# A change to a kernel

A Trainium2 kernel in raw Bass. Each change is traced through the code before it is run; then its result is given, and at the end why.

## The inputs

From the reference program:

~~~python
kernel_name = 'mk_early_fusion_d1_tok_img1024_r4_94aa29'
~~~

The reference program's inputs, by name, type and shape:

~~~text
x: float32 [8, 3, 128, 128]
txt: float32 [8, 77, 256]
L0_tok_Wp: float32 [256, 768]
L0_tok_b: float32 [256]
L0_attn_q_w1: float32 [256, 256]
L0_attn_q_b1: float32 [256]
L0_attn_q_w2: float32 [256, 256]
L0_attn_q_b2: float32 [256]
L0_attn_k_w1: float32 [256, 256]
L0_attn_k_b1: float32 [256]
L0_attn_k_w2: float32 [256, 256]
L0_attn_k_b2: float32 [256]
L0_attn_v_w: float32 [256, 256]
L0_attn_v_b: float32 [256]
L0_attn_g_w: float32 [256, 256]
L0_attn_g_b: float32 [256]
L0_attn_p_w: float32 [256, 256]
L0_attn_p_b: float32 [256]
L0_ffn_Wg: float32 [256, 8]
L0_ffn_W1: float32 [8, 256, 352]
L0_ffn_W2: float32 [8, 256, 352]
L0_ffn_W3: float32 [8, 352, 256]
L0_ffn_Ws1: float32 [256, 704]
L0_ffn_Ws2: float32 [256, 704]
L0_ffn_Ws3: float32 [704, 256]
~~~

## The kernel

This version passes the check below. Parts that the changes do not touch are left out, as marked.

~~~python
from contextlib import ExitStack
import concourse.bass as bass
from concourse import mybir
F32 = mybir.dt.float32
F32R = mybir.dt.float32r
U32 = mybir.dt.uint32
ALU = mybir.AluOpType
ACT = mybir.ActivationFunctionType
AX_X = mybir.AxisListType.X
P = 128
B, CH, IMG = 8, 3, 128
PATCH = 16
NP = (IMG // PATCH) ** 2
NT = 77
N = NP + NT
T = B * N
C = 256
KC = C // P
PD = CH * PATCH * PATCH
KP = PD // P
HEADS, HD = 16, 16
SCALE = float(HD) ** -0.5
EPS = 1e-5
E = 8
H = 352
HS = 704
KH = -(-H // P)
# ... lines 28 to 33 stand in the diff
XS = 8
TF = -(-T // P)
LAST = T - (TF - 1) * P
SLOTS = (2 * T + E * (P - 1)) // P
ROW = C + 4
NOBODY = 4096.0
# ... lines 40 to 42 left out
def fused_layer(nc, x, txt, Wp, tok_b, q_w1, q_b1, q_w2, q_b2, k_w1, k_b1, k_w2, k_b2, v_w, v_b,
                g_w, g_b, p_w, p_b, Wg, W1, W2, W3, Ws1, Ws2, Ws3, pos, out):
    h_dram = nc.dram_tensor("h_dram", [T, C], F32, kind="Internal").ap()
    mix_dram = nc.dram_tensor("mix_dram", [B, HEADS * N * HD], F32, kind="Internal").ap()
    slot_dram = nc.dram_tensor("slot_dram", [SLOTS * P, ROW], F32, kind="Internal").ap()
    out2d = out.rearrange("b t c -> (b t) c")
    with ExitStack() as ctx:
        at = [-(-nc.sbuf_base // 32) * 32]
        def place(name, shape, dt=F32, where=None):
            size = 4
            for n in shape[1:]:
                size *= n
            size = -(-size // 32) * 32
            off = at[0] if where is None else where[0]
            t = nc.alloc_sbuf_tensor_at(name, shape, dt, offset=off)
            if where is None:
                at[0] += size
            else:
                where[0] += size
                assert where[0] <= where[1], (name, where)
            return t
        def sem(name):
            return ctx.enter_context(nc.semaphore(name))
        e0 = at[0]
        w12 = place("w12", [P, E, KC, 2 * H])
        w3 = place("w3", [P, E, KH, C])
        under = [e0, at[0]]
        xst = place("xst", [P, CH, PATCH * IMG // 2], where=under)
        xrs = place("xrs", [P, CH, PATCH * IMG // 2], where=under)
        wpn = place("wpn", [P, KC, PD], where=under)
# ... lines 73 to 85 stand in the diff
        ws12 = place("ws12", [P, KC, 2 * HS], where=over)
        x2T = place("x2T", [P, KC, T], where=over)
        sil = place("sil", [P, 2, SW], where=over)
        lg = place("lg", [P, TF, E], where=over)
        lg2 = place("lg2", [P, TF, E], where=over)
        eq = place("eq", [P, TF, E], where=over)
        oh1 = place("oh1", [P, TF, E], where=over)
        oh2 = place("oh2", [P, TF, E], where=over)
        both = place("both", [P, TF, E], where=over)
        assert over[0] >= a0 + E * KH * C * 4
        xn2 = place("xn2", [P, TF, ROW], where=over)
        m1 = place("m1", [P, TF], where=over)
        m2 = place("m2", [P, TF], where=over)
        mx1 = place("mx1", [P, TF], where=over)
        mx2 = place("mx2", [P, TF], where=over)
        dif = place("dif", [P, TF], where=over)
        ex = place("ex", [P, TF], where=over)
        exs = place("exs", [P, TF], where=over)
        cnt = place("cnt", [P, E], where=over)
        cmpt = place("cmpt", [P, E, TF], where=over)
        ntl = place("ntl", [P, E], where=over)
        cume = place("cume", [P, E, E], where=over)
        base = place("base", [P, E], where=over)
        upto = place("upto", [P, E], where=over)
        g0 = at[0]
# ... lines 111 to 123 stand in the diff
        xn = place("xn", [P, TA, C])
        hI = place("hI", [P, TI, C])
        tx = place("tx", [P, B, C])
        over = [n0, at[0]]
# ... lines 128 to 135 stand in the diff
        tokb = place("tokb", [P, C])
        hsT = place("hsT", [P, NCH, KS, SW], where=[hs0, at[0]])
        assert hs0 + KS * SW * 4 <= w0
        over = [hs0, at[0]]
        sl_xTh = place("sl_xTh", [P, 2, C], F32R, where=over)
        sl_xTl = place("sl_xTl", [P, 2, C], F32R, where=over)
        assert over[0] <= hs0 + KS * SW * 4
        sl_s = place("sl_s", [P, 2, H], where=over)
        sl_h = place("sl_h", [P, 2, H], where=over)
        sl_hTh = place("sl_hTh", [P, 2, KH * P], F32R, where=over)
        sl_hTl = place("sl_hTl", [P, 2, KH * P], F32R, where=over)
        sl_y = place("sl_y", [P, 2, C], where=over)
        sl_x = place("sl_x", [P, 2, C])
        xsT = place("xsT", [P, 2, C])
        ident = place("ident", [P, P])
        ones = place("ones", [P, P])
        before = place("before", [P, P])
# ... lines 153 to 156 left out
        cb = place("cb", [P, 3, KC])
# ... lines 158 to 182 left out
        assert at[0] <= nc.sbuf_usable_end, at[0]
        ps = ctx.enter_context(nc.psum_tensor("ps", [P, 8, 512], F32))
        ld_wp, ld_x, ld_tx, ld_wn = sem("ld_wp"), sem("ld_x"), sem("ld_tx"), sem("ld_wn")
        ld_b, ld_ws, ld_we = sem("ld_b"), sem("ld_ws"), sem("ld_we")
        ld_xs = [sem(f"ld_xs{i}") for i in range(TF)]
        ld_hb = sem("ld_hb")
        ld_tail = sem("ld_tail")
        h_out, slot_zero = sem("h_out"), sem("slot_zero")
        mix_out = [sem(f"mix_out{b}") for b in range(B)]
        slot_out, out_init = sem("slot_out"), sem("out_init")
        sl_ld = [sem(f"sl_ld{i}") for i in range(2)]
        sl_add = sem("sl_add")
        k_set, k_ready, k_empty, w3_z = sem("k_set"), sem("k_ready"), sem("k_empty"), sem("w3_z")
# ... lines 196 to 204 stand in the diff
        hb_r, xs_t, xs_c, y_p, h2_r, st2, mv2, sd2, rs2_r, n2, n2_t, n2_c, r_l, lg_r, lg_z = (
            sem(n) for n in ("hb_r", "xs_t", "xs_c", "y_p", "h2_r", "st2", "mv2", "sd2", "rs2_r", "n2",
                             "n2_t", "n2_c", "r_l", "lg_r", "lg_z"))
        rt, rt_both, rt_pre, rt_dif, rt_ex, rt_done, rt_row = (
            sem(n) for n in ("rt", "rt_both", "rt_pre", "rt_dif", "rt_ex", "rt_done", "rt_row"))
        we_h, we_l = sem("we_h"), sem("we_l")
        s_up, s_sil, s_h, s_dn, s_o = (sem(n) for n in ("s_up", "s_sil", "s_h", "s_dn", "s_o"))
        sl_tx, sl_xh, sl_xl, sl_a, sl_b, sl_si, sl_hr, sl_th, sl_hh, sl_hl, sl_yp, sl_yr, sl_d, sl_g = (
            sem(n) for n in ("sl_tx", "sl_xh", "sl_xl", "sl_a", "sl_b", "sl_si", "sl_hr", "sl_th", "sl_hh", "sl_hl",
                             "sl_yp", "sl_yr", "sl_d", "sl_g"))
        block = ctx.enter_context(nc.Block())
        def cols(u):
            if u < TI:
                return P, slice(u * P, (u + 1) * P)
            return NT, slice(B * NP + (u - TI) * NT, B * NP + (u - TI + 1) * NT)
        def tile_of(gp, j):
            return gp if j == 0 else TI + 2 * gp + j - 1
        def last_batch(i):
            return (i * P + rows_of(i) - 1) // N
        def by_row(t, c):
            return t[:, c, :].rearrange("p (r w k) -> p w r k", w=8, k=PATCH)
        def by_patch(t, c):
# ... lines 227 to 232 stand in the diff
        GROUPS = [(2 * k, 2 * k + 1) for k in range(TF // 2)] + [(TF - 1,)]
        TURN2 = (5, 6)
        RANKS = P
        SPLIT0 = len(UPS) - E
        EARLY = 2 * (TI - 1)
# ... lines 238 to 243 stand in the diff
            n = rows_of(i)
            for b in range((i * P) // N, last_batch(i) + 1):
                q.wait_ge(mix_out[b], 32)
            if i >= XS:
                q.wait_ge(xs_t, i - XS + 1)
            q.dma_start(xs[0:n, i % XS, :], mix_rows[i * P:i * P + n, :]).then_inc(ld_xs[i], 16)
        def load_x(q, hf):
            for b in range(B):
# ... lines 252 to 254 left out
        def _(sp_):
            load_x(sp_, 0)
            sp_.dma_start(tx[0:NT, :, :], txt.rearrange("b t c -> t b c")).then_inc(ld_tx, 16)
            for n, w in enumerate((q_w1, k_w1, v_w, g_w, q_w2, k_w2, p_w)):
                sp_.dma_start(wnat[:, n, :, :], w.rearrange("(k p) c -> p k c", p=P)).then_inc(ld_wn, 16)
            sp_.dma_start(wg[:, :, :], Wg.rearrange("(k p) e -> p k e", p=P)).then_inc(ld_wn, 16)
            hv = h_dram.rearrange("(b t) c -> b t c", t=N)
            sp_.dma_start(hv[:, NP:N, :].rearrange("b t c -> b (t c)"), txt.rearrange("b t c -> b (t c)")).then_inc(h_out, 16)
            for i in range(TI):
                sp_.wait_ge(hi_r, i + 1)
                for j in range(2):
                    sp_.dma_start(hv[2 * i + j, 0:NP, :], hI[j * NP:(j + 1) * NP, i, :]).then_inc(h_out, 16)
            sp_.wait_ge(xn_t, 6)
            sp_.wait_ge(h_out, 16 * (1 + B))
            full = HS // P
            sp_.dma_start(ws3[:, 0:full, :], Ws3[0:full * P, :].rearrange("(k p) c -> p k c", p=P)).then_inc(ld_ws, 16)
            sp_.dma_start(ws3[0:HS - full * P, full, :], Ws3[full * P:HS, :]).then_inc(ld_ws, 16)
            sp_.wait_ge(xn_t, 6)
            sp_.dma_start(hb[:, 0:TF - 1, :], h_dram[0:(TF - 1) * P, :].rearrange("(i p) c -> p i c", p=P)).then_inc(ld_hb, 16)
# ... lines 274 to 285 stand in the diff
                v = mix_dram[b].rearrange("(h d n) -> d h n", h=HEADS, n=HD)
                r = (b % 2) * NP
                if b == B - 2:
# ... lines 289 to 294 stand in the diff
                while b % 2 and loaded < TF and last_batch(loaded) <= b:
                    load_rows(sp_, loaded, mix_rows)
                    loaded += 1
            for i in range(TF):
                sp_.wait_ge(s_o, i + 1)
                sp_.dma_start(out2d[i * P:i * P + rows_of(i), :], hb[0:rows_of(i), i, :]).then_inc(out_init, 16)
                if i == 4:
                    sp_.wait_ge(slot_out, 2 * TF * 16)
                    for s in range(2):
                        sp_.dma_start(sl_x[:, s, :], slot_dram[s * P:(s + 1) * P, 0:C]).then_inc(sl_ld[s], 16)
                    sp_.dma_start(tail[:, :, :], slot_dram[:, C:ROW].rearrange("(s p) c -> p s c", p=P)).then_inc(ld_tail, 16)
            def slot_load(s, j):
                sp_.wait_ge(sl_tx, s - 1)
                sp_.dma_start(sl_x[:, j, :], slot_dram[bass.ds(s * P, P), 0:C]).then_inc(sl_ld[j], 16)
            with sp_.Fori(1, SLOTS // 2) as i:
# ... lines 310 to 312 left out
            sp_.wait_ge(out_init, TF * 16)
            sp_.wait_ge(sl_add, SLOTS * 16)
        @block.gpsimd
        def _(pool):
            pool.memset(ident[:, :], 0.0).then_inc(k_set, 1)
# ... lines 318 to 325 left out
            pool.affine_select(out=ident[:, :], in_=ident[:, :], compare_op=ALU.not_equal, fill=1.0, base=0,
# ... lines 327 to 330 left out
                               pattern=[[1, P]], channel_multiplier=-1).then_inc(k_ready, 1)
            pool.affine_select(out=e_lt[:, :, :], in_=e_lt[:, :, :], compare_op=ALU.is_gt, fill=0.0, base=0,
                               pattern=[[1, E], [-1, E]], channel_multiplier=0).then_inc(k_ready, 1)
            bl = blocks[:, :, :].rearrange("p k (b n) -> p (k b) n", n=HD)
            pool.affine_select(out=bl, in_=bl, compare_op=ALU.is_ge, fill=0.0, base=0,
                               pattern=[[0, KC], [-HD, P // HD], [0, HD]], channel_multiplier=1).then_inc(k_set, 1)
# ... lines 337 to 342 stand in the diff
            pool.iota(tile_at[:, :], pattern=[[P, TF]], base=0, channel_multiplier=0, **io).then_inc(k_ready, 1)
            pool.iota(slot_no[:, :], pattern=[[1, SLOTS]], base=0, channel_multiplier=0, **io).then_inc(k_ready, 1)
            pool.iota(tok_no[:, :], pattern=[[P, TF]], base=0, channel_multiplier=1, **io).then_inc(k_ready, 1)
            row = lambda a: a.partition_broadcast(P)
            for j in range(2):
                pool.dma_start(posb[j * NP:(j + 1) * NP, :], pos).then_inc(ld_b, 16)
            pool.dma_start(tokb[:, :], row(tok_b)).then_inc(ld_b, 16)
            for n, w in enumerate((q_b1, k_b1, v_b)):
                pool.dma_start(cb[:, n, :], w.rearrange("(k p) -> p k", p=P), allow_slow_non_contiguous=True).then_inc(ld_b, 16)
            pool.dma_start(gb[:, :], row(g_b)).then_inc(ld_b, 16)
# ... lines 353 to 364 stand in the diff
            pool.wait_ge(ld_b, 16 * BIASES)
# ... lines 366 to 371 stand in the diff
                n = rows_of(i)
                for j in range(2):
                    pool.indirect_dma_start(
                        out=slot_dram, out_offset=bass.IndirectOffsetOnAxis(ap=posu[0:n, j, i:i + 1], axis=0),
                        in_=xn2[0:n, i, :], in_offset=None).then_inc(slot_out, 16)
            pool.wait_ge(out_init, TF * 16)
            pool.wait_ge(sl_g, 2)
            for s in range(SLOTS):
# ... lines 380 to 382 left out
                pool.indirect_dma_start(
                    out=out2d, out_offset=bass.IndirectOffsetOnAxis(ap=idx[:, s:s + 1], axis=0),
                    in_=sl_y[:, s % 2, :], in_offset=None, bounds_check=T - 1, oob_is_err=False,
# ... lines 386 to 388 left out
        def _(act):
            act.dma_start(wpn[:, :, :], Wp.rearrange("(k p) d -> p k d", p=P)).then_inc(ld_wp, 16)
            load_x(act, 1)
            for f in range(3):
                act.wait_ge(wp_t, f + 1)
                act.activation(wpT[:, 2 * f:2 * f + 2, :], ps[:, f, :].rearrange("p (a c) -> p a c", a=2), ACT.Copy).then_inc(wp_c, 1)
            act.wait_ge(ld_x, 32 * B)
            act.activation(by_patch(xrs, 1), by_row(xst, 1), ACT.Copy).then_inc(xr_a, 1)
            act.wait_ge(k_ready, CONSTS)
            act.wait_ge(mv_r, B)
# ... lines 399 to 412 stand in the diff
                r, _c = cols(tile_of(v // 3, v % 3))
                act.wait_ge(sp_y, v + 1)
                if v >= 3:
                    act.wait_ge(sp_q, v - 2)
                act.activation(spa[0:r, v % 3, :], spy[0:r, v % 3, :], ACT.Abs).then_inc(sp_a, 1)
                act.wait_ge(sp_a, v + 1)
                act.activation(spa[0:r, v % 3, :], spa[0:r, v % 3, :], ACT.Exp, scale=-1.0).then_inc(sp_e, 1)
                act.wait_ge(sp_e, v + 1)
                act.activation(spa[0:r, v % 3, :], spa[0:r, v % 3, :], ACT.Ln, bias=1.0).then_inc(sp_l, 1)
            def mix_copy(k):
# ... lines 423 to 425 left out
                n = len(GROUPS[k])
                act.activation(xsT[:, 0:n, :], ps[:, 6, 0:n * C].rearrange("p (a c) -> p a c", c=C), ACT.Copy).then_inc(xs_c, 1)
            for n, (c, w, m) in enumerate(P1):
                if n == 0:
                    act.wait_ge(ld_b, 16 * BIASES)
                if n == len(P1) // NCH:
# ... lines 432 to 439 stand in the diff
            for u in range(TA):
                act.wait_ge(pg_b, u + 1)
                r, _c = cols(u)
                act.activation(g[0:r, u, :], g[0:r, u, :], ACT.Gelu).then_inc(pg_c, 1)
            act.preload_act_table_set("natural_log_exp_and_others")
            for gp in range(TI):
                more = gp + 1 < TI
# ... lines 447 to 453 left out
            def deviations(i0, i1):
                act.wait_ge(mv2, i1)
                act.activation(rs[:, i0:i1], mv[:, i0:i1, 1], ACT.Sqrt, bias=eps[:, 0:1]).then_inc(sd2, 1)
            def x2_copy(i):
                n = rows_of(i)
                act.wait_ge(n2_t, i + 1)
                act.activation(x2T[:, :, i * P:i * P + n], ps[:, TURN2[i % 2], 0:C].rearrange("p (k c) -> p k c", k=KC)[:, :, 0:n],
                               ACT.Copy).then_inc(n2_c, 1)
# ... lines 462 to 468 left out
            def high12(e):
                act.activation(w12h[:, e, :, :], w12[:, e, :, :], ACT.Copy).then_inc(we_h, 1)
            def high3(e):
                act.activation(w3h[:, e, :, :], w3[:, e, :, :], ACT.Copy).then_inc(we_h, 1)
# ... lines 473 to 477 left out
            mix_copy(TI - 1)
            silu_up(2)
            mix_copy(TI)
# ... lines 481 to 488 left out
            act.wait_ge(ld_we, 16 * 4 * E)
            act.wait_ge(at_g, 2 * B)
            act.wait_ge(mix_out[B - 2], 32)
            act.wait_ge(mix_out[B - 1], 32)
# ... lines 493 to 498 left out
            act.wait_ge(w3_z, 1)
            for e in range(E):
                high3(e)
            def x_high(s, j):
                act.wait_ge(sl_tx, s + 1)
                act.activation(sl_xTh[:, j, :].rearrange("p (k c) -> p k c", k=KC), ps[:, 4 * j:4 * j + 2, 384:512],
                               ACT.Copy).then_inc(sl_xh, 1)
            def silu(s, j):
                act.wait_ge(sl_a, s + 1)
                act.activation(sl_s[:, j, :], ps[:, 4 * j, 0:H], ACT.Silu).then_inc(sl_si, 1)
            def h_high(s, j):
                act.wait_ge(sl_th, s + 1)
                act.activation(sl_hTh[:, j, :], ps[:, 4 * j + 2, 0:KH * P], ACT.Copy).then_inc(sl_hh, 1)
            def gated(s, j, first=False):
                act.wait_ge(sl_yp, s + 1)
                if not first:
                    act.wait_ge(sl_add, 16 * (s - 1))
                act.activation(sl_y[:, j, :], ps[:, 4 * j + 3, 0:C], ACT.Copy, scale=gate[:, bass.ds(s, 1)]).then_inc(sl_yr, 1)
# ... lines 517 to 521 left out
            def act_body(s, j, first=False):
# ... lines 523 to 525 left out
                gated(s, j, first)
# ... lines 527 to 539 left out
        def _(dve):
            dve.wait_ge(ld_x, 32 * B)
            for c in (0, 2):
                dve.tensor_copy(by_patch(xrs, c), by_row(xst, c)).then_inc(xr_d, 1)
            dve.memset(mv[:, :, :], 0.0).then_inc(st_r, 1)
            dve.wait_ge(st_r, 1)
            dve.wait_ge(ld_tx, 16)
            for b in range(B):
                dve.bn_stats(st[0:NT, TI + b, :], tx[0:NT, b, :]).then_inc(st_r, 1)
            for b in range(B):
                dve.wait_ge(st_r, b + 2)
                dve.bn_aggr(mv[0:NT, TI + b, :], st[0:NT, TI + b, :]).then_inc(mv_r, 1)
            for f in range(KP):
                dve.wait_ge(x_t, f + 1)
                c, w0 = f // 2, (f % 2) * 4
                dve.tensor_copy(patchT[:, 2 * c:2 * c + 2, :].rearrange("p h (q w) -> p h q w", w=8)[:, :, :, w0:w0 + 4],
                                ps[:, 4 + f % 4, :].rearrange("p (w h q) -> p h q w", w=4, h=2)).then_inc(x_c, 1)
            dve.wait_ge(ld_b, 16 * BIASES)
            dve.tensor_tensor(posb[:, :], posb[:, :], tokb[:, :], ALU.add).then_inc(posb_r, 1)
            dve.wait_ge(posb_r, 1)
            dve.wait_ge(sd_r, 1)
            dve.reciprocal(rs2[:, TI:TA], rs[:, TI:TA]).then_inc(rs_r, 1)
            dve.wait_ge(rs_r, 1)
# ... lines 563 to 568 stand in the diff
                dve.wait_ge(hi_r, i + 1)
# ... lines 570 to 581 stand in the diff
                if v >= 3:
                    dve.wait_ge(sp_q, v - 2)
                dve.tensor_tensor(spy[0:r, v % 3, :], ps[0:r, 4 + v % 2, :], qkb[0:r, :], ALU.add).then_inc(sp_y, 1)
            def soft_out(v):
                r, _c = cols(tile_of(v // 3, v % 3))
                dve.wait_ge(sp_l, v + 1)
# ... lines 588 to 613 left out
            def gate_mix(b):
                j, r = b % 2, (b % 2) * NP
                dve.wait_ge(at_o, b + 1)
                if b == 0:
                    dve.wait_ge(pg_c, TA)
                if b >= 2:
                    dve.wait_ge(mix_out[b - 2], 32)
                dve.tensor_tensor(ogi[r:r + NP, j, :], ps[r:r + NP, 2 + j, 0:C], g[r:r + NP, b // 2, :], ALU.mult).then_inc(at_g, 1)
                dve.tensor_tensor(ogt[0:NT, j, :], ps[0:NT, 2 + j, C:2 * C], g[0:NT, TI + b, :], ALU.mult).then_inc(at_g, 1)
            def stream(k):
                dve.wait_ge(y_p, k + 1)
                for a, i in enumerate(GROUPS[k]):
# ... lines 626 to 636 left out
            def normed(k, i0, i1):
# ... lines 638 to 640 left out
                for i in range(i0, i1):
                    n = rows_of(i)
                    dve.tensor_scalar(xn2[0:n, i, 0:C], hb[0:n, i, :], mv[0:n, i, 0:1], rs2[0:n, i:i + 1],
                                      ALU.subtract, ALU.mult).then_inc(n2, 1)
            for v in range(3):
                soft_in(v)
            for u in range(TA):
                r, _c = cols(u)
                dve.wait_ge(pg, u + 1)
                dve.tensor_tensor(g[0:r, u, :], ps[0:r, u % 4, 0:C], gb[0:r, :], ALU.add).then_inc(pg_b, 1)
                if u % 2 and u // 2 < 3:
                    soft_out(u // 2)
            for gp in range(TI):
                more = gp + 1 < TI
# ... lines 655 to 674 left out
            dve.wait_ge(at_o, B)
# ... lines 676 to 684 left out
            def low12(e):
                dve.wait_ge(we_h, e + 1)
                dve.tensor_tensor(w12l[:, e, :, :], w12[:, e, :, :], w12h[:, e, :, :], ALU.subtract).then_inc(we_l, 1)
            def low3(e):
                dve.wait_ge(we_h, E + e + 1)
                dve.tensor_tensor(w3l[:, e, :, :], w3[:, e, :, :], w3h[:, e, :, :], ALU.subtract).then_inc(we_l, 1)
            shared_h(0)
            shared_h(1)
            stream(TI - 1)
            shared_h(2)
            stream(TI)
# ... lines 696 to 701 left out
            full = (TF - 1) * E
            dve.tensor_copy(lg[:, 0:TF - 1, :], ps[:, 4, 0:full].rearrange("p (t e) -> p t e", e=E)).then_inc(lg_r, 1)
            dve.tensor_copy(lg[0:LAST, TF - 1, :], ps[0:LAST, 4, full:full + E]).then_inc(lg_r, 1)
# ... lines 705 to 727 left out
            dve.tensor_tensor(dif[:, :], m2[:, :], m1[:, :], ALU.subtract).then_inc(rt_dif, 1)
# ... lines 729 to 765 left out
            def x_low(s, j):
                dve.wait_ge(sl_xh, s + 1)
                dve.tensor_tensor(sl_xTl[:, j, :].rearrange("p (k c) -> p k c", k=KC), ps[:, 4 * j:4 * j + 2, 384:512],
                                  sl_xTh[:, j, :].rearrange("p (k c) -> p k c", k=KC), ALU.subtract).then_inc(sl_xl, 1)
# ... lines 770 to 773 left out
            dve.tensor_tensor(dg[:, :], tail[:, :, 1], tail[:, :, 2], ALU.subtract).then_inc(sl_d, 1)
# ... lines 775 to 779 left out
            def h_low(s, j):
                dve.wait_ge(sl_hh, s + 1)
                dve.tensor_tensor(sl_hTl[:, j, :], ps[:, 4 * j + 2, 0:KH * P], sl_hTh[:, j, :], ALU.subtract).then_inc(sl_hl, 1)
            def h_prod(s, j):
                dve.wait_ge(sl_si, s + 1)
                dve.wait_ge(sl_b, s + 1)
                dve.tensor_tensor(sl_h[:, j, :], sl_s[:, j, :], ps[:, 4 * j + 1, 0:H], ALU.mult).then_inc(sl_hr, 1)
# ... lines 787 to 799 left out
        def _(pe):
            pe.wait_ge(k_ready, CONSTS)
            pe.wait_ge(ld_wp, 16)
            for f in range(3):
                for kt in (2 * f, 2 * f + 1):
                    c0 = (kt % 2) * (PD // 2) + kt // 2
                    for k in range(KC):
                        ins = pe.transpose(ps[:, f, (kt % 2) * C + k * P:(kt % 2) * C + (k + 1) * P],
                                           wpn[:, k, c0:c0 + 3 * (P - 1) + 1:3], ident[:, :])
                ins.then_inc(wp_t, 1)
            pe.wait_ge(xr_d, 2)
            pe.wait_ge(xr_a, 1)
            for f in range(KP):
                if f >= 4:
                    pe.wait_ge(x_c, f - 3)
                for w in range(4):
# ... lines 816 to 821 stand in the diff
                for kt in range(KP):
# ... lines 823 to 843 stand in the diff
                                           xn[0:r, u0 + j, k * P:(k + 1) * P], ident[0:r, 0:r])
                ins.then_inc(xn_t, 1)
# ... lines 846 to 873 stand in the diff
                pe.wait_ge(sp_q, 3 * (b // 2) + 3)
                if b >= 2:
                    pe.wait_ge(at_m3, b - 1)
                for m in range(KC):
                    qc, kc = slice(m * P, (m + 1) * P), slice(C + m * P, C + (m + 1) * P)
                    pe.matmul(ps[:, b % 2, qc], qk[r:r + NP, s, 0, kc], qk[r:r + NP, s, 0, qc], start=True, stop=False)
                    ins = pe.matmul(ps[:, b % 2, qc], qk[0:NT, s, 1 + b % 2, kc], qk[0:NT, s, 1 + b % 2, qc],
# ... lines 881 to 888 left out
            def spread(b):
                pe.wait_ge(at_r, b // 2 + 1)
                for m in range(KC):
                    ins = pe.matmul(ps[:, b % 2, C + m * P:C + (m + 1) * P], zr[:, b % 2, m:m + 1].broadcast_to([P, P]),
                                    ident[:, :], start=True, stop=True)
                ins.then_inc(at_zb, 1)
            def mixed(b):
                r = (b % 2) * NP
# ... lines 897 to 899 left out
                for m in range(KC):
                    cs = slice(m * P, (m + 1) * P)
                    pe.matmul(ps[r:r + NP, 2 + b % 2, cs], vT[:, m, b * NP:(b + 1) * NP], mm3[:, b % 2, cs], start=True, stop=True)
                for m in range(KC):
                    cs = slice(m * P, (m + 1) * P)
                    ins = pe.matmul(ps[0:NT, 2 + b % 2, C + m * P:C + (m + 1) * P], vT[:, m, cols(TI + b)[1]],
                                    mm3[:, b % 2, cs], start=True, stop=True)
                ins.then_inc(at_o, 1)
            def project(k):
                for a, i in enumerate(GROUPS[k]):
# ... lines 910 to 913 left out
                    for c in range(KC):
                        ins = pe.transpose(ps[:, 6, a * C + c * P:a * C + c * P + n], xs[0:n, i % XS, c * P:(c + 1) * P], ident[0:n, 0:n])
                    if n < P:
                        for c in range(KC):
                            ins = pe.transpose(ps[:, 6, c * P + n:(c + 1) * P], xs[0:P - n, i % XS, c * P:(c + 1) * P],
                                               ident[0:P - n, 0:P - n])
                ins.then_inc(xs_t, 1)
                pe.wait_ge(xs_c, k + 1)
                if k >= 1:
                    pe.wait_ge(h2_r, GROUPS[k][0])
# ... lines 924 to 930 stand in the diff
                n = rows_of(i)
                pe.wait_ge(n2, i + 1)
                if i >= 2:
                    pe.wait_ge(n2_c, i - 1)
                for c in range(KC):
                    ins = pe.transpose(ps[:, TURN2[i % 2], c * P:c * P + n], xn2[0:n, i, c * P:(c + 1) * P], ident[0:n, 0:n])
                ins.then_inc(n2_t, 1)
            def route(i):
                n = rows_of(i)
                pe.wait_ge(n2_c, i + 1)
                for c in range(KC):
                    ins = pe.matmul(ps[0:n, 4, i * E:(i + 1) * E], x2T[:, c, i * P:i * P + n], wg[:, c, :],
# ... lines 943 to 957 stand in the diff
                v = 3 * gp + 3
                gram(2 * gp)
                gram(2 * gp + 1)
                if more:
                    layer2(v)
# ... lines 963 to 973 left out
            def shared_up(v):
                m, c = UPS[v]
                r = P if m < KS - 1 else HS - m * P
                cs = chunk(c)
                if v >= 2:
                    pe.wait_ge(s_h, v - 1)
                for n in range(2):
                    for k in range(KC):
                        ins = pe.matmul(ps[0:r, PAIR[v % 2] + n, 0:rows_in(cs)], ws12[:, k, n * HS + m * P:n * HS + m * P + r],
                                        x2T[:, k, cs], start=(k == 0), stop=(k == KC - 1))
                ins.then_inc(s_up, 1)
            pe.wait_ge(sp_y, 3 * TI)
            pe.wait_ge(xs_c, TI - 1)
# ... lines 987 to 992 left out
            pe.wait_ge(at_m3, B)
            pe.wait_ge(at_g, 2 * B)
            shared_up(0)
            shared_up(1)
            project(TI - 1)
            shared_up(2)
            project(TI)
# ... lines 1000 to 1008 left out
            full = (TF - 1) * E
            flat = both[:, :, :].rearrange("p t e -> p (t e)")
            pe.matmul(ps[:, 4, RANKS:RANKS + full], before[:, :], flat[:, 0:full], start=True, stop=False, skip_group_check=True)
            pe.matmul(ps[:, 4, RANKS + full:RANKS + full + E], before[0:LAST, :], flat[0:LAST, full:full + E], start=False, stop=False, skip_group_check=True)
# ... lines 1013 to 1021 left out
            for i in range(TF):
                n = rows_of(i)
                c, c0 = i * P // SW, i * P % SW
# ... lines 1025 to 1028 left out
                for k in range(KS):
                    r = P if k < KS - 1 else HS - k * P
                    ins = pe.matmul(ps[0:n, DOWN[i % 4], 0:C], hsT[0:r, c, k, c0:c0 + n], ws3[0:r, k, :],
                                    start=(k == 0), stop=(k == KS - 1))
                ins.then_inc(s_dn, 1)
            def x_turn(s, j, i):
                pe.wait_ge(sl_ld[j], 16 * (i + 1))
                for k in range(KC):
                    ins = pe.transpose(ps[:, 4 * j + k, 384:512], sl_x[:, j, k * P:(k + 1) * P], ident[:, :])
                ins.then_inc(sl_tx, 1)
            def up(s, j, e):
                pe.wait_ge(sl_xl, s + 1)
                for n, done in ((0, sl_a), (1, sl_b)):
                    for k in range(KC):
                        at12 = bass.ds(e * (KC * 2 * H) + k * 2 * H + n * H, H)
                        for x, w in ((sl_xTh, w12hf), (sl_xTh, w12lf), (sl_xTl, w12hf)):
                            ins = pe.matmul(ps[:, 4 * j + n, 0:H], x[:, j, k * P:(k + 1) * P], w[:, at12],
                                            start=(k == 0 and w is w12hf and x is sl_xTh), stop=(k == KC - 1 and x is sl_xTl))
                    ins.then_inc(done, 1)
            def h_turn(s, j):
                pe.wait_ge(sl_hr, s + 1)
                for k in range(KH):
                    c0 = min(k * P, H - P)
                    ins = pe.transpose(ps[:, 4 * j + 2, k * P:(k + 1) * P], sl_h[:, j, c0:c0 + P], ident[:, :])
                ins.then_inc(sl_th, 1)
            def down(s, j, e, first=False):
                pe.wait_ge(sl_hl, s + 1)
                if not first:
                    pe.wait_ge(sl_yr, s - 1)
                for k in range(KH):
                    at3 = bass.ds(e * (KH * C) + k * C, C)
                    for h, w in ((sl_hTh, w3hf), (sl_hTh, w3lf), (sl_hTl, w3hf)):
                        ins = pe.matmul(ps[:, 4 * j + 3, 0:C], h[:, j, k * P:(k + 1) * P], w[:, at3],
                                        start=(k == 0 and w is w3hf and h is sl_hTh), stop=(k == KH - 1 and h is sl_hTl))
# ... lines 1063 to 1073 left out
            def pe_body(s, j, i, first=False, turn=True, more=True):
# ... lines 1075 to 1080 left out
                down(s, j, expert(s), first)
# ... lines 1082 to 1102 left out
def kernel(**inputs):
# ... lines 1104 to 1113 left out
    args.append(nc.dram_tensor("out_0_dram", (B, N, C), _mybir.dt.float32, kind="ExternalOutput").ap())
# ... lines 1115 to 1117 left out
~~~

## The check

Each version is built for the chip and then run in the instruction-level simulator with its race detector on. The run must end, and the outputs must be finite and agree with the reference within bounds. A version can fail by a data race, a semaphore race, a deadlock, NaN or inf, wrong values, a read of memory that it has not written, or a refusal by the build. The simulator fills memory that was never written with NaN and refuses most reads of bytes that still belong to an earlier tile.

## Change 1, to the kernel above

~~~diff
--- before.py
+++ after.py
@@ -28,6 +28,7 @@
 KS = -(-HS // P)
 NCH = 3
 CW = T // NCH
+XT = KC * T + P - NT + 1
 SW = 384
 TI = B // 2
 TA = TI + B
@@ -73,13 +74,19 @@
         wpT = place("wpT", [P, KP, C], where=under)
         patchT = place("patchT", [P, KP, B * NP], where=under)
         wnat = place("wnat", [P, 7, KC, C], where=under)
-        QW1, KW1, VW, GW, QW2, KW2, PW = range(7)
+        QW1, KW1, VW, GW, QW2, KW2 = range(6)
         w12l = nc.alloc_sbuf_tensor_at("w12l", [P, E, KC, 2 * H], F32R, offset=e0)
         w3l = nc.alloc_sbuf_tensor_at("w3l", [P, E, KH, C], F32R, offset=e0 + E * KC * 2 * H * 4)
+        w30 = e0 + E * KC * 2 * H * 4
+        over = [w30, at[0]]
+        xTl = place("xTl", [P, XT], F32R, where=over)
+        k1Tl = place("k1Tl", [P, XT], F32R, where=over)
+        over[0] = max(over[0], under[0])
+        wTl2 = place("wTl2", [P, 2, KC, C], F32R, where=over)
         a0 = at[0]
-        xT = place("xT", [P, KC, T])
-        q1T = place("q1T", [P, KC, T])
-        k1T = place("k1T", [P, KC, T])
+        xTh = place("xTh", [P, XT], F32R)
+        q1Th = place("q1Th", [P, XT], F32R)
+        k1Th = place("k1Th", [P, XT], F32R)
         vT = place("vT", [P, KC, T])
         over = [a0, at[0]]
         w3h = nc.alloc_sbuf_tensor_at("w3h", [P, E, KH, C], F32R, offset=a0)
@@ -111,13 +118,17 @@
         g = place("g", [P, TA, C])
         qk = place("qk", [P, 2, 3, 2 * C])
         spy = place("spy", [P, 3, 2 * C])
+        q1s = place("q1s", [P, 4, CW], where=[at[0], at[0] + 3 * 2 * C * 4])
         spa = place("spa", [P, 3, 2 * C])
+        l0 = at[0]
+        wTl1 = nc.alloc_sbuf_tensor_at("wTl1", [P, 4, KC, C], F32R, offset=l0)
         mm2 = place("mm2", [P, 2, C])
         zs = place("zs", [P, 2, KC])
         zr = place("zr", [P, 2, KC])
         mm3 = place("mm3", [P, 2, C])
         ogi = place("ogi", [P, 2, C])
         ogt = place("ogt", [P, 2, C])
+        assert l0 + 4 * KC * C * 4 <= at[0]
         over = [g0, at[0]]
         w12h = place("w12h", [P, E, KC, 2 * H], F32R, where=over)
         n0 = at[0]
@@ -128,8 +139,12 @@
         ws3 = place("ws3", [P, KS, C], where=over)
         hb = place("hb", [P, TF, C], where=over)
         hs0 = over[0]
+        at[0] += 32
+        q1Tl = nc.alloc_sbuf_tensor_at("q1Tl", [P, XT], F32R, offset=hs0)
+        assert hs0 + XT * 4 <= at[0]
         w0 = at[0]
-        wT = place("wT", [P, 7, KC, C])
+        wTh = place("wTh", [P, 6, KC, C], F32R)
+        pwT = place("pwT", [P, KC, C])
         xs = place("xs", [P, XS, C], where=[w0, w0 + 4 * KC * C * 4])
         qkb = place("qkb", [P, 2 * C])
         posb = place("posb", [P, C])
@@ -196,9 +211,10 @@
         wp_t, wp_c, x_t, x_c = sem("wp_t"), sem("wp_c"), sem("x_t"), sem("x_c")
         xr_a, xr_d = sem("xr_a"), sem("xr_d")
         posb_r, emb, hi_r = sem("posb_r"), sem("emb"), sem("hi_r")
-        w_t, w_c = sem("w_t"), sem("w_c")
-        st_r, mv_r, sd_r, rs_r, xn_r, xn_t, xn_c = (sem(n) for n in ("st_r", "mv_r", "sd_r", "rs_r", "xn_r", "xn_t", "xn_c"))
-        p1, p1_c, pg, pg_b, pg_c = (sem(n) for n in ("p1", "p1_c", "pg", "pg_b", "pg_c"))
+        w_t, w_c, w_l = sem("w_t"), sem("w_c"), sem("w_l")
+        st_r, mv_r, sd_r, rs_r, xn_r, xn_t, xn_c, xn_l, pads = (
+            sem(n) for n in ("st_r", "mv_r", "sd_r", "rs_r", "xn_r", "xn_t", "xn_c", "xn_l", "pads"))
+        p1, p1_c, p1_h, p1_l, pg, pg_b, pg_c = (sem(n) for n in ("p1", "p1_c", "p1_h", "p1_l", "pg", "pg_b", "pg_c"))
         sp, sp_y, sp_a, sp_e, sp_l, sp_q = (sem(n) for n in ("sp", "sp_y", "sp_a", "sp_e", "sp_l", "sp_q"))
         at_a, at_m, at_m2, at_z, at_zs, at_r, at_zb, at_m3, at_o, at_g = (
             sem(n) for n in ("at_a", "at_m", "at_m2", "at_z", "at_zs", "at_r", "at_zb", "at_m3", "at_o", "at_g"))
@@ -227,6 +243,7 @@
             return t[:, c, :].rearrange("p (w r k) -> p w r k", w=8, k=PATCH)
         CONSTS = 12
         P1 = [(c, w, m) for c in range(NCH - 1, -1, -1) for w in range(3) for m in range(KC)]
+        SPLITS = [n for n, (_c, w, _m) in enumerate(P1) if w < 2]
         BIASES = 10
         PAIR = (0, 2)
         UPS = [(m, c) for c in range(NCH) for m in range(KS)]
@@ -238,6 +255,14 @@
         DOWN = (4, 5, 6, 7)
         def chunk(c):
             return slice(c * SW, min((c + 1) * SW, T))
+        def wl(w):
+            return wTl1[:, w, :, :] if w < QW2 else wTl2[:, w - QW2, :, :]
+        def turned(f):
+            w = 2 * NT if f < 4 else 2 * P
+            c0 = B * NP + f * w if f < 4 else (f - 4) * w
+            return c0, w
+        def parts(x):
+            return x[:, 0:KC * T].rearrange("p (k t) -> p k t", k=KC)
         def rows_in(s):
             return s.stop - s.start
         def load_rows(q, i, mix_rows):
@@ -274,12 +299,9 @@
             sp_.dma_start(hb[0:LAST, TF - 1, :], h_dram[(TF - 1) * P:T, :]).then_inc(ld_hb, 16)
             sp_.wait_ge(emb, TI)
             sp_.wait_ge(w_t, 7)
-            full = H // P
             for e in range(E):
                 sp_.dma_start(w12[:, e, :, 0:H], W1[e].rearrange("(k p) h -> p k h", p=P)).then_inc(ld_we, 16)
                 sp_.dma_start(w12[:, e, :, H:2 * H], W2[e].rearrange("(k p) h -> p k h", p=P)).then_inc(ld_we, 16)
-                sp_.dma_start(w3[:, e, 0:full, :], W3[e, 0:full * P, :].rearrange("(k p) c -> p k c", p=P)).then_inc(ld_we, 16)
-                sp_.dma_start(w3[KH * P - H:P, e, full, :], W3[e, full * P:H, :]).then_inc(ld_we, 16)
             mix_rows = mix_dram.rearrange("b (t c) -> (b t) c", c=C)
             loaded = 0
             for b in range(B):
@@ -289,6 +311,10 @@
                     sp_.wait_ge(sp, 3 * TI)
                     for n, w in enumerate((Ws1, Ws2)):
                         sp_.dma_start(ws12[:, :, n * HS:(n + 1) * HS], w.rearrange("(k p) h -> p k h", p=P)).then_inc(ld_ws, 16)
+                    full = H // P
+                    for e in range(E):
+                        sp_.dma_start(w3[:, e, 0:full, :], W3[e, 0:full * P, :].rearrange("(k p) c -> p k c", p=P)).then_inc(ld_we, 16)
+                        sp_.dma_start(w3[KH * P - H:P, e, full, :], W3[e, full * P:H, :]).then_inc(ld_we, 16)
                 sp_.wait_ge(at_g, 2 * b + 2)
                 sp_.dma_start(v[0:NP], ogi[r:r + NP, b % 2, :].rearrange("p (h n) -> p h n", n=HD)).then_inc(mix_out[b], 16)
                 sp_.dma_start(v[NP:N], ogt[0:NT, b % 2, :].rearrange("p (h n) -> p h n", n=HD)).then_inc(mix_out[b], 16)
@@ -337,6 +363,8 @@
             pool.wait_ge(k_set, 7)
             pool.affine_select(out=bl, in_=bl, compare_op=ALU.is_ge, fill=0.0, base=HD - 1,
                                pattern=[[0, KC], [HD, P // HD], [0, HD]], channel_multiplier=-1).then_inc(k_ready, 1)
+            for x in (xTh, q1Th, k1Th):
+                pool.memset(x[:, KC * T:XT], 0.0).then_inc(pads, 1)
             io = dict(allow_small_or_imprecise_dtypes=True)
             pool.iota(e_up[:, :], pattern=[[1, E]], base=0, channel_multiplier=0, **io).then_inc(k_ready, 1)
             pool.iota(e_dn[:, :], pattern=[[-1, E]], base=E, channel_multiplier=0, **io).then_inc(k_ready, 1)
@@ -353,12 +381,9 @@
             pool.dma_start(qkb[:, 0:C], row(q_b2)).then_inc(ld_b, 16)
             pool.dma_start(qkb[:, C:2 * C], row(k_b2)).then_inc(ld_b, 16)
             pool.dma_start(pb[:, :], row(p_b)).then_inc(ld_b, 16)
-            pool.wait_ge(emb, TI)
-            pool.wait_ge(w_t, 7)
-            pool.memset(w3[0:KH * P - H, :, KH - 1, :], 0.0).then_inc(w3_z, 1)
             pool.memset(empty[:, C:C + 1], NOBODY).then_inc(k_empty, 1)
             pool.wait_ge(k_empty, 1)
-            pool.wait_ge(ld_we, 16 * 4 * E)
+            pool.wait_ge(ld_we, 16 * 2 * E)
             pool.dma_start(slot_dram.rearrange("(s p) c -> p s c", p=P),
                            empty[:, :].unsqueeze(1).broadcast_to([P, SLOTS, ROW])).then_inc(slot_zero, 16)
             pool.wait_ge(ld_hb, 32)
@@ -366,6 +391,8 @@
             for i in range(TF):
                 n = rows_of(i)
                 pool.tensor_tensor(hb[0:n, i, :], hb[0:n, i, :], pb[0:n, :], ALU.add).then_inc(hb_r, 1)
+            pool.wait_ge(sp, 3 * TI)
+            pool.memset(w3[0:KH * P - H, :, KH - 1, :], 0.0).then_inc(w3_z, 1)
             pool.wait_ge(slot_zero, 16)
             pool.wait_ge(rt_done, 1)
             for i in range(TF):
@@ -399,14 +426,15 @@
             act.activation(rs[:, TI:TA], mv[:, TI:TA, 1], ACT.Sqrt, bias=eps[:, 0:1]).then_inc(sd_r, 1)
             for f in range(7):
                 act.wait_ge(w_t, f + 1)
-                act.activation(wT[:, f, :, :], ps[:, 4 + f % 4, :].rearrange("p (a c) -> p a c", a=2), ACT.Copy).then_inc(w_c, 1)
+                act.activation(wTh[:, f, :, :] if f < 6 else pwT[:, :, :],
+                               ps[:, 4 + (f + 2) % 4, :].rearrange("p (a c) -> p a c", a=2), ACT.Copy).then_inc(w_c, 1)
             act.wait_ge(mv_r, TA)
             act.activation(rs[:, 0:TI], mv[:, 0:TI, 1], ACT.Sqrt, bias=eps[:, 0:1]).then_inc(sd_r, 1)
             def xn_copy(f):
                 act.wait_ge(xn_t, f + 1)
-                w = 2 * NT if f < 4 else 2 * P
-                c0 = B * NP + f * w if f < 4 else (f - 4) * w
-                act.activation(xT[:, :, c0:c0 + w], ps[:, f % 4, :].rearrange("p (k c) -> p k c", k=KC)[:, :, 0:w], ACT.Copy).then_inc(xn_c, 1)
+                c0, w = turned(f)
+                act.activation(parts(xTh)[:, :, c0:c0 + w], ps[:, f % 4, :].rearrange("p (k c) -> p k c", k=KC)[:, :, 0:w],
+                               ACT.Copy).then_inc(xn_c, 1)
             for f in range(4):
                 xn_copy(f)
             def soft(v):
@@ -432,8 +460,14 @@
                     xn_copy(4)
                     xn_copy(5)
                 act.wait_ge(p1, n + 1)
-                act.activation((q1T, k1T, vT)[w][:, m, c * CW:(c + 1) * CW], ps[:, 4 + n % 4, 0:CW], ACT.Gelu,
-                               bias=cb[:, w, m:m + 1]).then_inc(p1_c, 1)
+                if w < 2:
+                    i = SPLITS.index(n)
+                    if i >= 4:
+                        act.wait_ge(p1_l, i - 3)
+                    y = q1s[:, i % 4, :]
+                else:
+                    y = vT[:, m, c * CW:(c + 1) * CW]
+                act.activation(y, ps[:, 4 + n % 4, 0:CW], ACT.Gelu, bias=cb[:, w, m:m + 1]).then_inc(p1_c, 1)
             act.preload_act_table_set("natural_log_exp_and_others")
             for v in range(3):
                 soft(v)
@@ -563,6 +597,24 @@
             for u in range(TI, TA):
                 dve.tensor_scalar(xn[0:NT, u, :], tx[0:NT, u - TI, :], mv[0:NT, u, 0:1], rs2[0:NT, u:u + 1],
                                   ALU.subtract, ALU.mult).then_inc(xn_r, 1)
+            def weight_low(f):
+                dve.wait_ge(w_c, f + 1)
+                dve.tensor_tensor(wl(f), ps[:, 4 + (f + 2) % 4, :].rearrange("p (a c) -> p a c", a=2), wTh[:, f, :, :],
+                                  ALU.subtract).then_inc(w_l, 1)
+            def xn_low(f):
+                c0, w = turned(f)
+                dve.wait_ge(xn_c, f + 1)
+                dve.tensor_tensor(parts(xTl)[:, :, c0:c0 + w], ps[:, f % 4, :].rearrange("p (k c) -> p k c", k=KC)[:, :, 0:w],
+                                  parts(xTh)[:, :, c0:c0 + w], ALU.subtract).then_inc(xn_l, 1)
+            def split(i):
+                c, w, m = P1[SPLITS[i]]
+                cs = slice(m * T + c * CW, m * T + (c + 1) * CW)
+                dve.wait_ge(p1_c, SPLITS[i] + 1)
+                dve.tensor_copy((q1Th, k1Th)[w][:, cs], q1s[:, i % 4, :]).then_inc(p1_h, 1)
+                dve.wait_ge(p1_h, i + 1)
+                dve.tensor_tensor((q1Tl, k1Tl)[w][:, cs], q1s[:, i % 4, :], (q1Th, k1Th)[w][:, cs], ALU.subtract).then_inc(p1_l, 1)
+            for f in range(4):
+                weight_low(f)
             for i in range(TI):
                 dve.wait_ge(emb, i + 1)
                 dve.tensor_tensor(hI[:, i, :], ps[:, i, 0:C], posb[:, :], ALU.add).then_inc(hi_r, 1)
@@ -570,12 +622,26 @@
                 dve.bn_stats(st[:, i, :], hI[:, i, :]).then_inc(st_r, 1)
                 dve.wait_ge(st_r, 2 + B + i)
                 dve.bn_aggr(mv[:, i, :], st[:, i, :]).then_inc(mv_r, 1)
+            weight_low(QW2)
+            weight_low(KW2)
+            for x in (xTl, k1Tl, q1Tl):
+                dve.memset(x[:, KC * T:XT], 0.0).then_inc(pads, 1)
+            for f in range(4):
+                xn_low(f)
             dve.wait_ge(sd_r, 2)
             dve.reciprocal(rs2[:, 0:TI], rs[:, 0:TI]).then_inc(rs_r, 1)
             dve.wait_ge(rs_r, 2)
             for u in range(TI):
                 dve.tensor_scalar(xn[:, u, :], hI[:, u, :], mv[:, u, 0:1], rs2[:, u:u + 1],
                                   ALU.subtract, ALU.mult).then_inc(xn_r, 1)
+            dve.wait_ge(h_out, 16 * (1 + B))
+            first = len(SPLITS) // NCH
+            for i in range(first):
+                split(i)
+            xn_low(4)
+            xn_low(5)
+            for i in range(first, len(SPLITS)):
+                split(i)
             def soft_in(v):
                 r, _c = cols(tile_of(v // 3, v % 3))
                 dve.wait_ge(sp, v + 1)
@@ -816,6 +882,20 @@
                     c0 = ((f % 2) * 4 + w) * P
                     ins = pe.transpose(ps[:, 4 + f % 4, w * P:(w + 1) * P], xrs[:, f // 2, c0:c0 + P], ident[:, :])
                 ins.then_inc(x_t, 1)
+            def weight_turn(f):
+                if f < 4:
+                    pe.wait_ge(x_c, 3 + f)
+                else:
+                    pe.wait_ge(w_c, f - 3)
+                    pe.wait_ge(w_l, f - 3)
+                for k in range(KC):
+                    for m in range(KC):
+                        ins = pe.transpose(ps[:, 4 + (f + 2) % 4, k * C + m * P:k * C + (m + 1) * P],
+                                           wnat[:, f, m, k * P:(k + 1) * P], ident[:, :])
+                ins.then_inc(w_t, 1)
+            pe.wait_ge(ld_wn, 16 * 8)
+            for f in range(4):
+                weight_turn(f)
             pe.wait_ge(x_c, KP)
             pe.wait_ge(wp_c, 3)
             for i in range(TI):
@@ -823,21 +903,14 @@
                     ins = pe.matmul(ps[:, i, 0:C], patchT[:, kt, i * P:(i + 1) * P], wpT[:, kt, :],
                                     start=(kt == 0), stop=(kt == KP - 1))
                 ins.then_inc(emb, 1)
-            pe.wait_ge(ld_wn, 16 * 8)
-            for f in range(7):
-                if f >= 4:
-                    pe.wait_ge(w_c, f - 3)
-                for k in range(KC):
-                    for m in range(KC):
-                        ins = pe.transpose(ps[:, 4 + f % 4, k * C + m * P:k * C + (m + 1) * P],
-                                           wnat[:, f, m, k * P:(k + 1) * P], ident[:, :])
-                ins.then_inc(w_t, 1)
+            for f in range(4, 7):
+                weight_turn(f)
             pe.wait_ge(hi_r, TI)
             def xn_turn(f):
                 r, u0, s = (NT, TI + 2 * f, 2 * f + 2) if f < 4 else (P, 2 * (f - 4), B + 2 * (f - 4) + 2)
                 pe.wait_ge(xn_r, s)
                 if f >= 4:
-                    pe.wait_ge(xn_c, f - 3)
+                    pe.wait_ge(xn_l, f - 3)
                 for k in range(KC):
                     for j in range(2):
                         ins = pe.transpose(ps[:, f % 4, k * C + j * r:k * C + (j + 1) * r],
@@ -846,28 +919,36 @@
             for f in range(4):
                 xn_turn(f)
             pe.wait_ge(w_c, 7)
+            pe.wait_ge(w_l, 6)
+            pe.wait_ge(pads, 6)
             for n, (c, w, m) in enumerate(P1):
                 if n == 0:
-                    pe.wait_ge(xn_c, 4)
+                    pe.wait_ge(xn_l, 4)
                 if n == len(P1) // NCH:
                     xn_turn(4)
                     xn_turn(5)
-                    pe.wait_ge(xn_c, 6)
+                    pe.wait_ge(xn_l, 6)
                 if n >= 4:
                     pe.wait_ge(p1_c, n - 3)
                 for k in range(KC):
-                    ins = pe.matmul(ps[:, 4 + n % 4, 0:CW], wT[:, w, k, m * P:(m + 1) * P],
-                                    xT[:, k, c * CW:(c + 1) * CW], start=(k == 0), stop=(k == KC - 1))
+                    ms, cs = slice(m * P, (m + 1) * P), slice(k * T + c * CW, k * T + (c + 1) * CW)
+                    passes = ((wTh[:, w, k, ms], xTh[:, cs]), (wTh[:, w, k, ms], xTl[:, cs]), (wl(w)[:, k, ms], xTh[:, cs]))
+                    for a, (lhs, rhs) in enumerate(passes):
+                        ins = pe.matmul(ps[:, 4 + n % 4, 0:CW], lhs, rhs, start=(k + a == 0), stop=(k == KC - 1 and a == 2))
                 ins.then_inc(p1, 1)
+            def token_major(out, src, cs, w):
+                for k in range(KC):
+                    c128 = slice(k * T + cs.start, k * T + cs.start + P)
+                    passes = ((src[0], wTh[:, w, k, :]), (src[0], wl(w)[:, k, :]), (src[1], wTh[:, w, k, :]))
+                    for a, (lhs, rhs) in enumerate(passes):
+                        ins = pe.matmul(out, lhs[:, c128], rhs, start=(k + a == 0), stop=(k == KC - 1 and a == 2))
+                return ins
             def layer2(v):
-                u = tile_of(v // 3, v % 3)
-                r, cs = cols(u)
+                cs = cols(tile_of(v // 3, v % 3))[1]
                 if v >= 2:
                     pe.wait_ge(sp_y, v - 1)
-                for n, (src, w) in enumerate(((q1T, QW2), (k1T, KW2))):
-                    for k in range(KC):
-                        ins = pe.matmul(ps[0:r, 4 + v % 2, n * C:(n + 1) * C], src[:, k, cs], wT[:, w, k, :],
-                                        start=(k == 0), stop=(k == KC - 1))
+                for n, (src, w) in enumerate((((q1Th, q1Tl), QW2), ((k1Th, k1Tl), KW2))):
+                    ins = token_major(ps[:, 4 + v % 2, n * C:(n + 1) * C], src, cs, w)
                 ins.then_inc(sp, 1)
             def gram(b):
                 s, r = (b // 2) % 2, (b % 2) * NP
@@ -924,7 +1005,7 @@
                 for a, i in enumerate(GROUPS[k]):
                     n = rows_of(i)
                     for c in range(KC):
-                        ins = pe.matmul(ps[0:n, 7, a * C:(a + 1) * C], xsT[:, a, c * P:c * P + n], wT[:, PW, c, :],
+                        ins = pe.matmul(ps[0:n, 7, a * C:(a + 1) * C], xsT[:, a, c * P:c * P + n], pwT[:, c, :],
                                         start=(c == 0), stop=(c == KC - 1))
                 ins.then_inc(y_p, 1)
             def turn2(i):
@@ -943,15 +1024,13 @@
                                     start=(c == 0), stop=(c == KC - 1))
                 ins.then_inc(r_l, 1)
             pe.wait_ge(p1_c, len(P1))
+            pe.wait_ge(p1_l, len(SPLITS))
             for v in range(3):
                 layer2(v)
             for u in range(TA):
-                r, cs = cols(u)
                 if u >= 4:
                     pe.wait_ge(pg_b, u - 3)
-                for k in range(KC):
-                    ins = pe.matmul(ps[0:r, u % 4, 0:C], xT[:, k, cs], wT[:, GW, k, :], start=(k == 0), stop=(k == KC - 1))
-                ins.then_inc(pg, 1)
+                token_major(ps[:, u % 4, 0:C], (xTh, xTl), cols(u)[1], GW).then_inc(pg, 1)
             pe.wait_ge(pg_b, TA)
             for gp in range(TI):
                 more = gp + 1 < TI
~~~

### Trace

1. Hunks in order.
 - Constants: adds `XT`.
 - Low buffers: `xTl`, `k1Tl`, `wTl2` go over w3 and the early buffers. `xTh`, `q1Th`, `k1Th` become flat F32R.
 - `q1s` goes over spa, `wTl1` over mm2 onward, `q1Tl` at hs0. `wT` is split into `wTh` and `pwT`.
 - Semaphores `w_l`, `xn_l`, `pads`, `p1_h`, `p1_l`; helpers `SPLITS`, `wl`, `turned`, `parts`.
 - SP: w3 loads move to b == B-2.
 - Pool: pad memsets; `ld_we` wait becomes 16*2*E; the w3 memset moves behind `sp`.
 - ACT: weight banks rotate to 4+(f+2)%4; q1/k1 go to `q1s`.
 - DVE: low parts, pads, splits.
 - PE: four weight turns before the embedding; three-pass matmuls; `token_major` with 128 stationary columns.

2. Sizes. T = 1128, KC*T = 2256, XT = 2256+128-77+1 = 2308. XT*4 = 9232, which `place` rounds to 9248. CW = 376, so the moving slices k*1128 + c*376 start even. The last text tile at k=1 ends at 2256-77+128 = 2307, inside 2308. At k=0 it runs into the k=1 columns, which are written. Its extra output rows are not used by the printed row-limited reads.

3. Weight banks. f=0..3 use banks 6,7,4,5. The embedding inputs used 4,5,6,7,4,5. `pe.wait_ge(x_c, 3 + f)` gives 3 for bank 6, 4 for bank 7, 5 for bank 4 and 6 for bank 5, each the last reader's count. f=4,5,6 reuse 6,7,4 after `w_c` and `w_l` at 1,2,3. P1 n=0 takes bank 4 after `w_c` 7 and `w_l` 6. No bank is reused early.

4. Can the new order lock? DVE runs `weight_low(0..3)` before hI. These need `w_c` 1..4, hence `w_t` 1..4, which PE gives before `emb`. `weight_low(4)` needs turn 4, which waits on `w_l` 1. `xn_low(0..3)` need text turns whose xn_r counts 2..8 precede them on DVE, and hi_r 4. ACT reaches those copies after mv_r TA, also already issued by DVE. In P1, SPLITS = 0,1,2,3,6,7,8,9,12,13,14,15. Four splits run, then `xn_low(4)` needs ACT's copy at n == 6, which needs xn_t 5, which needs `xn_l` 1. At n=6 ACT waits `p1_l` 1. At n=15, i=11, it waits 8. The chain advances to the end.

5. `q1s`: 4*376*4 = 6016 bytes inside spa's 6144. ACT rewrites slot i%4 after `p1_l` i-3. spa is first written after `sp_y`, itself behind PE's `wait_ge(p1_l, len(SPLITS))`. Closed by that line.

6. `wTl1` is 8192 bytes over mm2 onward. Its last reader is the pg loop; the attention that writes mm2 follows PE's `pe.wait_ge(pg_b, TA)`. `q1Tl` at hs0 may cover hI and tx. DVE waits `h_out` 144 before any split, so the stores of hI have finished. tx is read by earlier DVE instructions, which DVE's own later waits on `hi_r` cover.

7. Early region, bytes from e0. xst 0..12288, xrs ..24576, wpn ..30720, wpT ..36864, patchT ..49152, wnat 49152..63488 (7*2*256*4 = 14336). w12 takes 8*2*704*4 = 45056, so w30 is 45056. `xTl` is 45056..54304 and `k1Tl` is 54304..63552. `wTl2` starts at max(63552, 63488) = 63552 and ends at 67648, inside w3's end at 69632. wnat is thus covered by `xTl` and `k1Tl`. Who keeps PE's reads of wnat ahead of the writes?

8. First writes there are `dve.memset(x[:, KC * T:XT], 0.0)` for xTl, k1Tl, q1Tl. Pad offset is 2256*4 = 9024. xTl's pad is 54080..54288, in wnat[2] (53248..55296), which turn 2 has finished. k1Tl's pad is 54304+9024 = 63328 to 63536.

9. wnat[6] lies at 61440..63488. The last transpose of `weight_turn(6)` (k=1, m=1) reads bytes 61440+1024+512 = 62976 to 63488. The memset writes 63328..63488 of these, 160 bytes. What precedes the memset on DVE is `weight_low(KW2)`, which waits `w_c` 6. ACT's sixth copy waited for `w_t` 6, the turn f=5. Turn 6 is a later PE instruction gated only by `w_c` 3 and `w_l` 3.

10. Could another wait order it? `xn_low(0)` waits `xn_c` 1, which on ACT comes after `w_t` 7, but it stands after the memsets. Nothing printed in between waits on `w_t` 7, `w_c` 7 or `xn_t`. So PE's read and DVE's write are unordered. On likely timing the transpose ends first, yet nothing guarantees it; the architecture page of the Trainium skill says engines synchronize only through semaphores. The xTl and k1Tl data writes do come after `xn_c` 1, so only the pad is exposed.

11. `ld_we`. Pool waits 16*2*E = 256, the 16 w12 loads. SP later issues 16 w3 loads on the same semaphore, behind `sp` 12 but with no printed `ld_we` wait. The DMA page of the Trainium skill says completion is not FIFO per issuing engine, so w3 increments could help to meet 256 if no left-out line orders the w3 loads after Pool's wait. This would be a second weakness, a semaphore one, met much later, at attention batch 6.

12. Moved w3 loads: k1Tl and wTl2 are last read by layer2, all finished at `sp` 12; xTl by pg, which precedes the later layer2 calls on PE. The pool memset of w3 has the same `sp` wait. Both are ordered.

13. Weighing: the unordered pair over wnat[6] and k1Tl's pad is in every schedule's ordering and arises in the weight phase. The `ld_we` count is reached later. Whether the builder accepts F32R memsets cannot be read from the code. The forecast is a data race between PE's turn 6 and DVE's pad memset.

Verdict before the run: it fails with a data race (chance of passing: 10 in 100).

### Result

The version was refused by the build.

~~~text
AssertionError: memset: ap has dtype dt.float32r, which MEMSET cannot write (the compiler back end fails NEFF generation with NCC_IXCG864, an ISA check); memset a float32 bitcast of the access pattern instead, ap.bitcast(dt.float32), which fills it with the constant's float32 bits (a float32r matmul truncates the low 12 mantissa bits of whatever the tile holds)
  line 1194, in kernel: fused_layer(nc, *args)
  line 341, in fused_layer: @block.gpsimd
  line 367, in _: pool.memset(x[:, KC * T:XT], 0.0).then_inc(pads, 1)
~~~

## Trying a fix

The build refuses `pool.memset(x[:, KC * T:XT], 0.0)`, kernel line 367: the change made `xTh`, `q1Th` and `k1Th` F32R, a dtype MEMSET cannot write. The DVE loop over `xTl`, `k1Tl` and `q1Tl` has the same slip. Both need float32 bitcasts, keeping the zero pads that `token_major` reads. An ordering fault behind the refusal is mended too, and a suspected second one. DVE clears `k1Tl` bytes 63328 to 63488, inside `wnat[6]`, before anything orders that write after `weight_turn(6)`; waiting for `w_t` 7 does. Pool waits for `ld_we` 256, but, unless left-out lines order them, the 16 moved w3 loads can add increments before the 16 w12 loads have all landed. An SP wait for 256 ahead of them puts those increments after the counted ones, and both DMA groups can keep the semaphore.

~~~diff
--- before.py
+++ after.py
@@ -312,4 +312,5 @@
                     for n, w in enumerate((Ws1, Ws2)):
                         sp_.dma_start(ws12[:, :, n * HS:(n + 1) * HS], w.rearrange("(k p) h -> p k h", p=P)).then_inc(ld_ws, 16)
+                    sp_.wait_ge(ld_we, 16 * 2 * E)
                     full = H // P
                     for e in range(E):
@@ -365,5 +366,5 @@
                                pattern=[[0, KC], [HD, P // HD], [0, HD]], channel_multiplier=-1).then_inc(k_ready, 1)
             for x in (xTh, q1Th, k1Th):
-                pool.memset(x[:, KC * T:XT], 0.0).then_inc(pads, 1)
+                pool.memset(x[:, KC * T:XT].bitcast(F32), 0.0).then_inc(pads, 1)
             io = dict(allow_small_or_imprecise_dtypes=True)
             pool.iota(e_up[:, :], pattern=[[1, E]], base=0, channel_multiplier=0, **io).then_inc(k_ready, 1)
@@ -625,6 +626,7 @@
             weight_low(QW2)
             weight_low(KW2)
+            dve.wait_ge(w_t, 7)
             for x in (xTl, k1Tl, q1Tl):
-                dve.memset(x[:, KC * T:XT], 0.0).then_inc(pads, 1)
+                dve.memset(x[:, KC * T:XT].bitcast(F32), 0.0).then_inc(pads, 1)
             for f in range(4):
                 xn_low(f)
~~~

The six pads become float32 zero writes and `pads` still reaches 6. Turn 6 needs only `w_c` 3 and `w_l` 3, which come before the new DVE wait, so it cannot lock. SP issued all w12 loads earlier, so its wait ends too. No space is added. The remaining risk is a left-out early user of the new overlays, or an F32R rule on the odd stationary starts of the text tiles; neither looks likely. Chance of passing: 69 in 100.

The patched version passed the check.

The pass confirms that the float32 bitcasts cure the refusal for the check; the patched version was not run on a chip. No run shown here tested the SP wait alone. The printed lines call for `w_t` 7. The SP wait may order more than needed: "can add increments before" rests on a guess, since left-out lines may tie SP to Pool through `hb_r`. Where nothing else orders them, such a wait gives up overlap of the w3 loads with unfinished w12 loads.

## Why change 1 failed

The rule is the builder's, and its message gives it: a memset may not write a tile through a float32r access pattern. The bitcast changes only the dtype through which the pads are filled, so the same four bytes per element become zero. Before the change there was nothing to refuse: `xT`, `q1T` and `k1T` were float32 tiles of exactly `KC * T` columns, with no pad to fill.

On a chip. The build refuses this version, so no program exists and nothing reaches a chip.

The trace in hindsight. Step 13 failed: "Whether the builder accepts F32R memsets cannot be read from the code" left the legality of a new operand open and ranked a race above it. A build refusal precedes any race. Steps 1 and 8 had the memsets in view, and no step tested dtype against instruction. The printed lines of the kernel write F32R tiles by `activation` and `tensor_tensor`, and the change adds `tensor_copy`; memset on F32R was the new combination, which was a reason to check the rule.

Steps 7 to 10 recount correctly from the printed lines. The gap that they find was never run, since this version did not build; the patched version closes it with `dve.wait_ge(w_t, 7)`. Step 11's worry over `ld_we` played no part in the refusal. The patched version waits there too, so its pass does not show whether the worry was founded.

To carry over. When a change retypes buffers to float32r and adds a memset over them, check that the instruction may write that dtype before tracing order; here the accepted form is a memset of the float32 bitcast.
